# A change to a kernel

A Trainium2 kernel in raw Bass. Each change is traced through the code before it is run; then its result is given, and at the end why.

## The inputs

From the reference program:

~~~python
kernel_name = 'mk_flamingo_gated_d1_seqx_r8_5a0d71'
~~~

The reference program's inputs, by name, type and shape:

~~~text
x: float32 [32, 64, 512]
ctx_4096: float32 [32, 64, 512]
g_xattn: float32 [1]
g_ffn: float32 [1]
L0_xattn_Wq: float32 [64, 64]
L0_xattn_bq: float32 [64]
L0_xattn_Wk: float32 [64, 64]
L0_xattn_bk: float32 [64]
L0_xattn_Wv: float32 [64, 64]
L0_xattn_bv: float32 [64]
L0_xattn_Wo: float32 [64, 64]
L0_xattn_bo: float32 [64]
L0_ffn_W_res: float32 [16, 512]
L0_ffn_W_pre: float32 [4, 512]
L0_ffn_W_post: float32 [4, 512]
L0_ffn_H_res_base: float32 [4, 4]
L0_ffn_H_pre_base: float32 [4]
L0_ffn_H_post_base: float32 [4]
L0_ffn_gate: float32 [1]
L0_ffn_W_branch: float32 [128, 128]
~~~

## The kernel

This version passes the check below. Parts that the changes do not touch are left out, as marked.

~~~python
from contextlib import ExitStack
import numpy as np
import concourse.bass as bass
from concourse import mybir
F32 = mybir.dt.float32
BF16 = mybir.dt.bfloat16
ALU = mybir.AluOpType
ACT = mybir.ActivationFunctionType
AX = mybir.AxisListType
P = 128
B, C, T = 32, 64, 512
HEADS, WINDOW = 8, 16
HD = C // HEADS
SCALE = float(HD) ** -0.5
PAD = WINDOW // 2
U, V = 4, 4
TB = 32
NTB = T // TB
KW = 48
NBLK = NTB + 1
TP = NBLK * TB
VW = TB + 1
PAIRS = B // 2
GT = 4
NG = NTB // GT
GROUPS = PAIRS * NG
NS, DIM = 4, 128
NTOK = B * C
TILES = NTOK * NS // P
QT = P // TB
NLOG = NS * NS + 2 * NS
NCO = 2 * NS + 1
ITERS = 50
TAU = 0.1
LN_EPS = 1e-5
RMS_EPS = 1.1920929e-07
NEG = -1e30
LIFT = 2.0 ** 100
LN_LIFT = 100 * float(np.log(2.0))
C_BQ, C_BK, C_BV, C_BO, C_GX, C_GF, C_GATE, C_BASE = 0, 1, 2, 3, 4, 5, 6, 7
# ... lines 41 to 46 stand in the diff
    def at(self, off):
        return Step(self.i, self.c + off)
    def exists(self):
        return not self.fixed or 0 <= self.p < PAIRS
    @property
    def p(self):
        return self.i * 2 + self.c
    @property
    def b(self):
        return self.c % 2
    @property
    def uses(self):
        return self.i + (self.c // 2 + 1)
class Group:
    def __init__(self, step, g):
        self.step, self.g = step.at(g // NG), g % NG
    def at(self, off):
        return Group(self.step, self.g + off)
    def exists(self):
        return self.step.exists()
# ... lines 67 to 72 left out
def build(nc, x, ctxin, small, consts, w4, wl, wb, out, xn_dram, co_dram):
    with ExitStack() as ctx:
        def sb(name, shape, dt=F32):
# ... lines 76 to 78 left out
        def sem(name):
            return ctx.enter_context(nc.semaphore(name))
        def sem2(name):
            return [sem(f"{name}{b}") for b in range(2)]
        small_sb = sb("small_sb", [P, NSMALL])
        consts_sb = sb("consts_sb", [P, NCONST])
# ... lines 85 to 91 left out
        gains = sb("gains", [P, 8])
# ... lines 93 to 119 left out
        mv_all = sb("mv_all", [P, PAIRS, 2])
        xr = [sb(f"xr{b}", [P, QT, DIM]) for b in range(2)]
        xr_t = [sb(f"xr_t{b}", [P, QT * P]) for b in range(2)]
        z_all = sb("z_all", [P, PAIRS, QT * DIM])
        logit = sb("logit", [P, PAIRS, NLOG])
        s_ps = [pb(f"s_ps{b}", [P, 2, 512]) for b in range(2)]
# ... lines 126 to 135 left out
        q_mm, k_mm, v_mm, q_ev, k_ev, v_ev, vt = (sem(s) for s in ("q_mm", "k_mm", "v_mm", "q_ev", "k_ev", "v_ev", "vt"))
        sc, mx, hi, lo, sub, ex, tr, pv, dn, rd, ov, nrm = (
            sem(s) for s in ("sc", "mx", "hi", "lo", "sub", "ex", "tr", "pv", "dn", "rd", "ov", "nrm"))
        oc, wo, xres, x2_rdy = sem("oc"), sem("wo"), sem("xres"), sem("x2_rdy")
        st2_raw, st2, mvc, ln2_a, y2, nw2, xn2_rdy = (
            sem(s) for s in ("st2_raw", "st2", "mvc", "ln2_a", "y2", "nw2", "xn2_rdy"))
# ... lines 142 to 158 stand in the diff
        ctx_pair = ctxin.rearrange("(q b) c t -> q (b c) t", b=2)
        xn_pair = xn_dram.rearrange("(q r) n -> q r n", r=P)
        xn_tile = xn_dram.rearrange("(q t r) (j n) -> q (r j) t n", t=QT, r=TB, j=NS)
        def pick(ap, s):
            return ap[bass.ds(s.p, 1)].rearrange("a r n -> (a r) n")
        def pick_tile(ap, s):
            return ap[bass.ds(s.p, 1)].rearrange("a r t n -> (a r) t n")
        hbd = [sb(f"hbd{b}", [P, QT, TB, NS]) for b in range(2)]
        gbd = [sb(f"gbd{b}", [P, QT, TB, NS]) for b in range(2)]
        out_sb = [sb(f"out_sb{b}", [P, QT, DIM]) for b in range(2)]
        coef = sb("coef", [P, PAIRS, NS, NCO])
        crow = sb("crow", [P, PAIRS, QT * NCO])
        tok = sb("tok", [P, 8, PAIRS])
        gates = sb("gates", [P, PAIRS, 2, NS])
        gates_m = sb("gates_m", [P, 2, PAIRS, 2])
        m4 = sb("m4", [P, PAIRS, NS, NS])
        e4 = sb("e4", [P, PAIRS, NS, NS])
        sums = sb("sums", [P, PAIRS, NS])
# ... lines 177 to 186 stand in the diff
                sp.dma_start(consts_sb[:], consts).then_inc(w_ld, 16)
                sp.dma_start(w4_sb[:], w4).then_inc(w_ld, 16)
# ... lines 189 to 195 stand in the diff
                            sp.wait_ge(xn_rdy, s.p + 1)
                        sp.dma_start(x_in[s2.b][:], pick(x_pair, s2)).then_inc(x_ld[s2.b], 16)
                        if s.exists():
                            sp.wait_ge(v_mm, s.p + 1)
                            settle(sp)
                        sp.dma_start(ctx_in[s2.b][:], pick(ctx_pair, s2)).then_inc(c_ld[s2.b], 16)
                    if m1.exists():
                        if m1.at(-2).exists():
                            sp.wait_ge(x2_rdy, m1.p - 1)
                        sp.dma_start(x_res[m1.b][:], pick(x_pair, m1)).then_inc(r_ld[m1.b], 16)
                    if m2.exists():
                        sp.wait_ge(xn2_rdy, m2.p + 1)
                        sp.dma_start(pick(xn_pair, m2), xn2[m2.b][:]).then_inc(xn_st[m2.b], 16)
                    if m2.exists():
                        sp.wait_ge(xn_st[m2.b], m2.uses * 16)
                        settle(sp)
                        if m2.at(-2).exists():
                            sp.wait_ge(xt_mm, m2.p - 1)
                        sp.dma_start(xr[m2.b][:], pick_tile(xn_tile, m2)).then_inc(xr_ld[m2.b], 16)
                    if s1.exists():
                        sp.wait_ge(vt, s1.p + 1)
                        settle(sp)
                        last = Group(s1.at(-2), NG - 1)
                        if last.exists():
                            sp.wait_ge(pv, last.n + 1)
# ... lines 221 to 227 stand in the diff
                pe.wait_ge(const_rdy, 2)
                pe.wait_ge(zeroed, NZERO)
# ... lines 230 to 276 left out
                def logits(m):
# ... lines 278 to 282 left out
                    for j in range(NS):
                        mm = pe.matmul(b_ps[:, 0:NLOG], xr_t[m.b][:, j:QT * P:NS], wl_sb[:, j, :],
                                       start=(j == 0), stop=(j == NS - 1))
                    mm.then_inc(l_mm, 1)
                def branch(m, s1):
                    if s1.exists():
                        pe.wait_ge(q_ev, s1.p + 1)
                    for t in range(QT):
# ... lines 291 to 297 stand in the diff
                        if n.exists():
# ... lines 299 to 331 left out
                        if g == 3 and m1.exists():
                            pe.wait_ge(oc, m1.p + 1)
                            if s1.exists():
                                pe.wait_ge(k_ev, s1.p + 1)
# ... lines 336 to 342 stand in the diff
                v.tensor_copy(ident_bf[:], ident).then_inc(const_rdy, 1)
                v.tensor_copy(mask_bf[:], consts_sb[:, K_MASK:K_MASK + KW]).then_inc(const_rdy, 1)
# ... lines 345 to 355 left out
                v.reciprocal(gains[:, 7:8], gains[:, 6:7]).then_inc(vec_g, 1)
                v.wait_ge(vec_g, 2)
                v.tensor_tensor(gains[:, 4:5], gains[:, 7:8], gains[:, 1:2], ALU.mult).then_inc(vec_g, 1)
                v.wait_ge(vec_g, 3)
                v.tensor_tensor(gains[:, 5:6], gains[:, 1:2], gains[:, 4:5], ALU.subtract).then_inc(gain_rdy, 1)
                v.tensor_tensor(gains[:, 3:4], gains[:, 0:1], small_sb[:, C_BO:C_BO + 1], ALU.mult).then_inc(gain_rdy, 1)
# ... lines 362 to 368 stand in the diff
                        if g == 0 and m2.exists():
# ... lines 370 to 373 left out
                            v.scalar_tensor_tensor(x2[m2.b][:], b_ps[:], gains[:, 0:1], x_res[m2.b][:],
# ... lines 375 to 383 left out
                            v.tensor_copy(row(mv_all, m2), mv2[m2.b][:]).then_inc(mvc, 1)
                        if n.at(-2).exists():
                            m = n.at(-2)
                            v.wait_ge(ex, m.n + 1)
                            if m.at(-2).exists():
# ... lines 389 to 394 stand in the diff
                                v.wait_ge(lo, n.n - 1)
# ... lines 396 to 401 stand in the diff
                                v.wait_ge(wo, m1.p - 1)
                            v.transpose(o_c[m1.b][:], o_t[m1.b][:].rearrange("p a d -> p (a d)")).then_inc(oc, 1)
                        if g == 2 and s2.exists():
                            v.wait_ge(x_ld[s2.b], s2.uses * 16)
# ... lines 406 to 411 left out
                            settle(v)
                            v.bn_aggr(mv1[s2.b][:], stats1[:]).then_inc(st1, 1)
                        if g == 3 and s1.exists():
                            v.wait_ge(v_ev, s1.p + 1)
                            if m1.exists():
# ... lines 417 to 432 stand in the diff
                a.activation(gains[:, 0:1], small_sb[:, C_GX:C_GX + 1], ACT.Tanh).then_inc(act_g, 1)
                a.activation(gains[:, 1:2], small_sb[:, C_GF:C_GF + 1], ACT.Tanh).then_inc(act_g, 1)
                a.preload_act_table_set("natural_log_exp_and_others")
# ... lines 436 to 445 stand in the diff
                                a.wait_ge(sc, s1.at(-1).p * NG)
                            for u in range(U):
                                r = slice(TB * u, TB * u + TB)
                                ins = a.activation(q_bd[s1.b][r, :, u, :],
                                                   a_ps[r, :].rearrange("p (a t) -> p a t", t=TB),
                                                   ACT.Identity, bias=small_sb[r, C_BQ:C_BQ + 1])
# ... lines 452 to 455 left out
                        if g == 2 and s1.exists():
                            a.wait_ge(k_mm, s1.p + 1)
                            for h in range(V):
                                ins = a.activation(k_bd[s1.b][:, h, PAD:PAD + T], b_ps[:], ACT.Identity,
                                                   scale=head_mask[:, h:h + 1], bias=bk_head[:, h:h + 1])
                            ins.then_inc(k_ev, 1)
                        if g == 3 and s1.exists():
                            a.wait_ge(v_mm, s1.p + 1)
                            if s1.at(-2).exists():
# ... lines 465 to 470 stand in the diff
                            if m.at(-2).exists():
                                a.wait_ge(tr, m.n - 1)
# ... lines 473 to 478 stand in the diff
                                a.wait_ge(z_mm, m2.p - 1)
# ... lines 480 to 487 left out
                        if n.at(-3).exists():
# ... lines 489 to 493 left out
                            a.copy(den[m.b][:], o_all[:, :, :, TB]).then_inc(dn, 1)
                            if m.g == 0 and m.step.at(-2).exists():
                                a.wait_ge(oc, m.step.p - 1)
                            for h in range(V):
                                r = slice(TB * h, TB * h + TB)
                                dst = o_t[m.step.b][r, m.g * GT * U:(m.g + 1) * GT * U, :]
# ... lines 500 to 505 stand in the diff
                                a.wait_ge(xn_rdy, s.p + 1)
# ... lines 507 to 513 stand in the diff
                    pool.memset(t[:], 0.0).then_inc(zeroed, 1)
                pool.wait_ge(gain_rdy, 3)
                pool.wait_ge(zeroed, NZERO)
                def refine_and_apply(s, mv, ln, step, src, dst, done):
                    var, y, t = mv[:, 1:2], ln[:, 1:2], ln[:, 2:3]
                    settle(pool)
                    pool.tensor_scalar(t, var, LN_EPS, y, ALU.add, ALU.mult).then_inc(step, 1)
                    pool.wait_ge(step, s.p * 3 + 1)
                    settle(pool)
                    pool.tensor_scalar(ln[:, 3:4], t, y, -0.5, ALU.mult, ALU.mult).then_inc(step, 1)
                    pool.wait_ge(step, s.p * 3 + 2)
                    settle(pool)
                    pool.tensor_scalar(t, ln[:, 3:4], 1.5, y, ALU.add, ALU.mult).then_inc(step, 1)
# ... lines 527 to 533 stand in the diff
                        if n.exists():
                            pool.wait_ge(mx, n.n + 1)
                            if n.at(-2).exists():
                                pool.wait_ge(sub, n.n - 1)
                            settle(pool)
                            pool.tensor_copy(nm_hi[n.b][:], negmax[n.b][:]).then_inc(hi, 1)
                            pool.wait_ge(hi, n.n + 1)
                            pool.tensor_tensor(nm_lo[n.b][:], negmax[n.b][:], nm_hi[n.b][:],
                                               ALU.subtract).then_inc(lo, 1)
                        if n.at(-3).exists():
                            m = n.at(-3)
                            pool.wait_ge(ov, m.n + 1)
                            pool.wait_ge(rd, m.n + 1)
                            o = o_t[m.step.b][:, m.g * GT * U:(m.g + 1) * GT * U, :]
                            pool.tensor_tensor(o, o, rden[m.b][:].rearrange("p e u -> p (e u)").unsqueeze(2)
                                               .broadcast_to([P, GT * U, HD]), ALU.mult).then_inc(nrm, 1)
                        if g == 0 and m2.exists():
                            pool.wait_ge(y2, m2.p + 1)
                            if m2.at(-2).exists():
                                pool.wait_ge(xn_st[m2.b], (m2.uses - 1) * 16)
                            refine_and_apply(m2, mv2[m2.b], ln2[m2.b], nw2, x2[m2.b][:], xn2[m2.b][:], xn2_rdy)
                        if g == 1 and m1.exists():
                            pool.wait_ge(r_ld[m1.b], m1.uses * 16)
                            settle(pool)
                            pool.tensor_scalar(x_res[m1.b][:], x_res[m1.b][:], gains[:, 3:4], None,
                                               ALU.add).then_inc(xres, 1)
                        if g == 3 and s2.exists():
                            pool.wait_ge(y1, s2.p + 1)
# ... lines 562 to 780 stand in the diff
    from concourse.bass_utils import run_bass_kernel_spmd
# ... lines 782 to 814 left out
    xn_dram = nc.dram_tensor("xn_scratch", (NTOK, T), F32, kind="Internal").ap()
    co_dram = nc.dram_tensor("coef_scratch", (NTOK * NS, NCO), F32, kind="Internal").ap()
# ... lines 817 to 819 left out
~~~

## The check

Each version is built for the chip and then run in the instruction-level simulator with its race detector on. The run must end, and the outputs must be finite and agree with the reference within bounds. A version can fail by a data race, a semaphore race, a deadlock, NaN or inf, wrong values, a read of memory that it has not written, or a refusal by the build. The simulator fills memory that was never written with NaN and refuses most reads of bytes that still belong to an earlier tile.

## Change 1, to the kernel above

~~~diff
--- before.py
+++ after.py
@@ -41,6 +41,12 @@
 NSMALL = C_BASE + NLOG
 K_ID, K_MASK, K_TOK, K_HEAD = 0, P, P + KW, 2 * P + KW
 NCONST = K_HEAD + V
+BATCHES = ((0, 7), (7, PAIRS))
+FIRST_SINK = 5
+HALVES = 2 * (ITERS - 1)
+ROUNDS = (ITERS - 1) // BATCHES[0][1]
+assert ROUNDS * BATCHES[0][1] == ITERS - 1
+PER_GROUP = 4
 class Step:
     def __init__(self, i, c):
         self.i, self.c, self.fixed = i, c, isinstance(i, int)
@@ -142,17 +148,29 @@
         xt_mm, xt_ev, l_mm, l_ev, z_mm, z_ev = (sem(s) for s in ("xt_mm", "xt_ev", "l_mm", "l_ev", "z_mm", "z_ev"))
         def settle(eng):
             eng.sem_inc(settled, 1)
-        def run_pairs(eng, program):
+        def run_pairs(eng, program, prepare, wind_up):
             for i in (-1, 0, 1):
                 for c in range(2):
                     program(Step(i, c))
-            with eng.Fori(2, PAIRS // 2 - 1) as i:
+            with eng.Fori(2, FIRST_SINK) as i:
                 for c in range(2):
                     program(Step(i, c))
-            for i in (PAIRS // 2 - 1, PAIRS // 2):
+            prepare()
+            with eng.Fori(FIRST_SINK, PAIRS // 2 - 1) as i:
                 for c in range(2):
-                    program(Step(i, c))
+                    program(Step(i, c), sinking=True)
+            for c in range(2):
+                program(Step(PAIRS // 2 - 1, c), sinking=True)
+            program(Step(PAIRS // 2, 0))
+            wind_up()
+            program(Step(PAIRS // 2, 1))
             program(Step(PAIRS // 2 + 1, 0))
+        def nothing():
+            pass
+        class Half:
+            def __init__(self, group, k):
+                self.k = k
+                self.n = group.n * PER_GROUP + (k - 2 * FIRST_SINK * NG * PER_GROUP)
         def row(t, s):
             return t[:, bass.ds(s.p, 1), :].rearrange("p a n -> p (a n)")
         x_pair = x.rearrange("(q b) c t -> q (b c) t", b=2)
@@ -177,10 +195,164 @@
         lns = sb("lns", [P, PAIRS, NS])
         recs = sb("recs", [P, PAIRS, NS])
         vec_b, act_b, co_st, cr_ld = sem("vec_b"), sem("act_b"), sem("co_st"), sem("cr_ld")
-        red, lnd, rec, mul = sem2("red"), sem2("lnd"), sem2("rec"), sem2("mul")
+        red, lnd, rec, mul = ([sem(f"{s}{k}") for k in range(3)] for s in ("red", "lnd", "rec", "mul"))
         xr2_ld, out_st = sem2("xr2_ld"), sem2("out_st")
-        h_rdy, g_rdy, mix, out_rdy = sem("h_rdy"), sem("g_rdy"), sem("mix"), sem("out_rdy")
-        def stage_a(block):
+        h_rdy, out_rdy, g_rdy, mix = sem2("h_rdy"), sem2("out_rdy"), sem("g_rdy"), sem("mix")
+        def batch(k):
+            return slice(*BATCHES[k])
+        def size(g):
+            return g.stop - g.start
+        mid = (BATCHES[1][0] + BATCHES[1][1] + 1) // 2
+        streams = [batch(0), slice(BATCHES[1][0], mid), slice(mid, BATCHES[1][1])]
+        def over_j(t, g):
+            return t[:, g].unsqueeze(3).broadcast_to([P, size(g), NS, NS])
+        def over_i(t, g):
+            return t[:, g].unsqueeze(2).broadcast_to([P, size(g), NS, NS])
+        def cols(t, g):
+            return t[:, g].rearrange("p a i j -> p a j i")
+        def prepare_scalar(a, k):
+            g, done, seen = batch(k), [N_ACT * k], N_VEC * k
+            def answer(ins):
+                done[0] += 1
+                ins.then_inc(act_b, 1)
+                return done[0]
+            def after(name):
+                a.wait_ge(vec_b, seen + VB[name])
+            def ln_exp(src, bias):
+                a.wait_ge(act_b, answer(a.activation(tok[:, 0, g], src, ACT.Ln, bias=bias)))
+                answer(a.activation(tok[:, 1, g], tok[:, 0, g], ACT.Exp, scale=-0.5))
+            a.wait_ge(mvc, g.stop)
+            ln_exp(mv_all[:, g, 1], LN_EPS)
+            after("w")
+            ln_exp(tok[:, 7, g], 0.0)
+            after("gates_sub")
+            answer(a.activation(gates[:, g], gates[:, g], ACT.Exp))
+            after("z_sub")
+            answer(a.activation(e4[:, g], m4[:, g], ACT.Exp, scale=1.0 / TAU))
+            after("row_sum")
+            answer(a.activation(lns[:, g], sums[:, g], ACT.Ln))
+            after("col_sub")
+            answer(a.activation(e4[:, g], m4[:, g], ACT.Exp))
+            after("col_sum")
+            answer(a.activation(lns[:, g], sums[:, g], ACT.Ln))
+            after("col_ln")
+            answer(a.activation(m4[:, g], m4[:, g], ACT.Exp, bias=LN_LIFT))
+        def reciprocal_half(a, s, n):
+            g = streams[s]
+            a.wait_ge(red[s], n + 1)
+            a.activation(lns[:, g], sums[:, g], ACT.Ln, scale=1.0 / LIFT).then_inc(lnd[s], 1)
+            a.wait_ge(lnd[s], n + 1)
+            a.activation(recs[:, g], lns[:, g], ACT.Exp, scale=-1.0).then_inc(rec[s], 1)
+        def scale_half(v, s, n, parity):
+            g = streams[s]
+            v.wait_ge(rec[s], n + 1)
+            v.tensor_tensor(m4[:, g], m4[:, g], (over_i if parity else over_j)(recs, g), ALU.mult).then_inc(mul[s], 1)
+            v.wait_ge(mul[s], n + 1)
+            v.tensor_reduce(sums[:, g], m4[:, g] if parity else cols(m4, g), AX.X, ALU.add).then_inc(red[s], 1)
+        def linker(v, k):
+            n = [k]
+            def link(ins, name=None):
+                n[0] += 1
+                ins.then_inc(vec_b, 1)
+                v.wait_ge(vec_b, n[0])
+                assert name is None or VB[name] == (n[0] - 1) % N_VEC + 1, (name, n[0])
+            return link
+        def prepare_vector(v, k):
+            g, link = batch(k), linker(v, N_VEC * k)
+            m = size(g)
+            v.wait_ge(l_ev, g.stop)
+            v.wait_ge(mvc, g.stop)
+            def newton(arg, dst):
+                y, t, w = tok[:, 1, g], tok[:, 0, g], tok[:, 2, g]
+                link(v.tensor_tensor(t, arg, y, ALU.mult))
+                link(v.tensor_tensor(w, t, y, ALU.mult))
+                link(v.tensor_scalar(t, w, -0.5, 1.5, ALU.mult, ALU.add))
+                link(v.tensor_tensor(dst, t, y, ALU.mult))
+            rstd, rrms, std, diag, w = (tok[:, c, g] for c in (3, 4, 5, 6, 7))
+            var = mv_all[:, g, 1]
+            v.wait_ge(act_b, N_ACT * k + 2)
+            link(v.tensor_scalar(w, var, LN_EPS, None, ALU.add))
+            newton(w, rstd)
+            link(v.tensor_tensor(std, w, rstd, ALU.mult))
+            link(v.tensor_scalar(diag, std, gains[:, 5:6], None, ALU.add))
+            link(v.tensor_tensor(tok[:, 0, g], var, rstd, ALU.mult))
+            link(v.tensor_tensor(tok[:, 1, g], tok[:, 0, g], rstd, ALU.mult))
+            link(v.tensor_scalar(w, tok[:, 1, g], RMS_EPS, None, ALU.add), "w")
+            v.wait_ge(act_b, N_ACT * k + 4)
+            newton(w, rrms)
+            link(v.tensor_tensor(logit[:, g], logit[:, g], rrms.unsqueeze(2).broadcast_to([P, m, NLOG]), ALU.mult))
+            link(v.tensor_tensor(logit[:, g], logit[:, g], small_sb[:, C_BASE:C_BASE + NLOG].unsqueeze(1)
+                                 .broadcast_to([P, m, NLOG]), ALU.add))
+            gl = logit[:, g, NS * NS:].rearrange("p a (k n) -> p a k n", k=2)
+            gm0, gm1 = gates_m[:, 0, g], gates_m[:, 1, g]
+            link(v.tensor_reduce(gm0, gl, AX.X, ALU.max))
+            link(v.tensor_tensor(gates[:, g], gl, gm0.unsqueeze(3).broadcast_to([P, m, 2, NS]), ALU.subtract), "gates_sub")
+            zl = logit[:, g, 0:NS * NS].rearrange("p a (i j) -> p a i j", i=NS)
+            link(v.tensor_reduce(sums[:, g], zl, AX.X, ALU.max))
+            link(v.tensor_tensor(m4[:, g], zl, over_j(sums, g), ALU.subtract), "z_sub")
+            v.wait_ge(act_b, N_ACT * k + 5)
+            link(v.tensor_reduce(gm0, gates[:, g], AX.X, ALU.add))
+            link(v.reciprocal(gm1, gm0))
+            link(v.tensor_tensor(gates[:, g], gates[:, g], gm1.unsqueeze(3).broadcast_to([P, m, 2, NS]), ALU.mult))
+            link(v.tensor_scalar(gates[:, g, 1, :], gates[:, g, 1, :], gains[:, 1:2], None, ALU.mult))
+            v.wait_ge(act_b, N_ACT * k + 6)
+            link(v.tensor_reduce(sums[:, g], e4[:, g], AX.X, ALU.add), "row_sum")
+            v.wait_ge(act_b, N_ACT * k + 7)
+            m_rows = m4[:, g].rearrange("p a i j -> p (a i) j")
+            link(v.scalar_tensor_tensor(m_rows, m_rows, 1.0 / TAU, lns[:, g].rearrange("p a b -> p (a b)").unsqueeze(2)
+                                        .broadcast_to([P, m * NS, NS]), ALU.mult, ALU.subtract))
+            link(v.tensor_reduce(sums[:, g], cols(m4, g), AX.X, ALU.max))
+            link(v.tensor_tensor(m4[:, g], m4[:, g], over_i(sums, g), ALU.subtract), "col_sub")
+            v.wait_ge(act_b, N_ACT * k + 8)
+            link(v.tensor_reduce(sums[:, g], cols(e4, g), AX.X, ALU.add), "col_sum")
+            v.wait_ge(act_b, N_ACT * k + 9)
+            link(v.tensor_tensor(m4[:, g], m4[:, g], over_i(lns, g), ALU.subtract), "col_ln")
+            v.wait_ge(act_b, N_ACT * k + 10)
+            for s in (0,) if k == 0 else (1, 2):
+                v.tensor_reduce(sums[:, streams[s]], m4[:, streams[s]], AX.X, ALU.add).then_inc(red[s], 1)
+        def coefficients(v, k):
+            g, link = batch(k), linker(v, N_VEC * k + VB["col_ln"])
+            m = size(g)
+            shape = [P, m, NS, NS]
+            link(v.tensor_scalar(coef[:, g, :, 0:NS], cols(m4, g), 1.0 / LIFT, gains[:, 4:5], ALU.mult, ALU.mult))
+            dg = coef[:, g].rearrange("p a j k -> p a (j k)")[:, :, 0:NS * NCO:NCO + 1]
+            link(v.tensor_tensor(dg, dg, tok[:, 6, g].unsqueeze(2).broadcast_to([P, m, NS]), ALU.add))
+            link(v.tensor_tensor(coef[:, g, :, NS:2 * NS], gates[:, g, 0, :].unsqueeze(3).broadcast_to(shape),
+                                 gates[:, g, 1, :].unsqueeze(2).broadcast_to(shape), ALU.mult))
+            link(v.tensor_copy(coef[:, g, :, 2 * NS], mv_all[:, g, 0].unsqueeze(2).broadcast_to([P, m, NS])), "coef")
+        out_rows = out.rearrange("b c n -> (b c) n").rearrange("(q t r) (j n) -> q (r j) t n", t=QT, r=TB, j=NS)
+        m_ps = [s_ps[b][:, 0, :] for b in range(2)]
+        tok_mask = consts_sb[:, K_TOK:K_TOK + P].rearrange("p (t i) -> p t i", i=NS).unsqueeze(1)\
+            .broadcast_to([P, QT, TB, NS])
+        LO = BATCHES[1][0]
+        def run_batch(eng, program, k):
+            lo, hi = BATCHES[k]
+            first = 2 if k == 0 else lo + 2 + (lo % 2)
+            last = hi - hi % 2
+            for p in range(lo, first):
+                program(Step(p // 2, p % 2), k)
+            with eng.Fori(first // 2, last // 2) as i:
+                for c in range(2):
+                    program(Step(i, c), k)
+            for p in range(last, hi):
+                program(Step(p // 2, p % 2), k)
+        def coef_row(s, k):
+            return row(crow, s).rearrange("p (t k) -> p t k", k=NCO)[:, :, k:k + NS].unsqueeze(2)\
+                .broadcast_to([P, QT, TB, NS])
+        def spread(eng, s, dst, first, done):
+            if s.at(-2).exists():
+                eng.wait_ge(mix, s.p - 1)
+                settle(eng)
+            eng.tensor_tensor(dst[s.b][:], tok_mask, coef_row(s, first), ALU.mult).then_inc(done, 1)
+        def mean_add(eng, s, k):
+            eng.wait_ge(mix, s.p + 1)
+            if s.at(-2).exists():
+                eng.wait_ge(out_st[s.b], (s.uses - 1) * 16)
+            settle(eng)
+            mean = row(crow, s).rearrange("p (t k) -> p t k", k=NCO)[:, :, 2 * NS:NCO]
+            eng.tensor_tensor(out_sb[s.b][:], m_ps[s.b].rearrange("p (t n) -> p t n", t=QT),
+                              mean.broadcast_to([P, QT, DIM]), ALU.add).then_inc(out_rdy[k], 1)
+        with nc.Block() as block:
             @block.sync
             def _(sp):
                 sp.dma_start(small_sb[:], small).then_inc(w_ld, 16)
@@ -189,7 +361,7 @@
                 sp.dma_start(wl_sb[:], wl).then_inc(w_ld, 16)
                 sp.dma_start(wb_sb[:], wb).then_inc(w_ld, 16)
                 sp.wait_ge(zeroed, NZERO)
-                def pair(s):
+                def pair(s, sinking=False):
                     s2, s1, m1, m2 = s.at(2), s.at(1), s.at(-1), s.at(-2)
                     if s2.exists():
                         if s.exists():
@@ -221,7 +393,44 @@
                         for u in range(U):
                             r = slice(TB * u, TB * u + TB)
                             sp.dma_start(v_bd[s1.b][r, u, :, :], v_t[s1.b][r, :, :]).then_inc(vx[s1.b], 16)
-                run_pairs(sp, pair)
+                def relay(k):
+                    g = batch(k)
+                    rows_dram = co_dram[g.start * P * NS:g.stop * P * NS]
+                    sp.wait_ge(vec_b, N_VEC * k + VB["coef"])
+                    sp.dma_start(rows_dram.rearrange("(a p j) k -> p a (j k)", p=P, j=NS),
+                                 coef[:, g].rearrange("p a j k -> p a (j k)")).then_inc(co_st, 16)
+                    sp.wait_ge(co_st, 16 * (k + 1))
+                    sp.dma_start(crow[:, g].rearrange("p a (t k) -> p (a t) k", k=NCO),
+                                 rows_dram.rearrange("(t p) k -> p t k", p=P)).then_inc(cr_ld, 16)
+                def load_rows(s):
+                    sp.dma_start(xr[s.b][:], pick_tile(xn_tile, s)).then_inc(xr2_ld[s.b], 16)
+                def store(s, k):
+                    sp.wait_ge(out_rdy[k], s.p - (BATCHES[k][0] - 1))
+                    settle(sp)
+                    sp.dma_start(pick_tile(out_rows, s), out_sb[s.b][:]).then_inc(out_st[s.b], 16)
+                def turn(s, k):
+                    sp.wait_ge(mix, s.p - 1)
+                    settle(sp)
+                    load_rows(s)
+                    store(s.at(-2), k)
+                run_pairs(sp, pair, nothing, nothing)
+                relay(0)
+                sp.wait_ge(xt_mm, PAIRS)
+                for p in range(2):
+                    load_rows(Step(0, p))
+                with sp.Fori(1, 4) as i:
+                    for c in range(2):
+                        turn(Step(i, c), 0)
+                turn(Step(4, 0), 0)
+                relay(1)
+                with sp.Fori(4, PAIRS // 2 - 1) as i:
+                    for c in range(2):
+                        turn(Step(i, c + 1), 1)
+                turn(Step(PAIRS // 2 - 1, 1), 1)
+                for c in range(2):
+                    store(Step(PAIRS // 2 - 1, c), 1)
+                for s in out_st:
+                    sp.wait_ge(s, 16 * PAIRS // 2)
             @block.tensor
             def _(pe):
                 pe.wait_ge(w_ld, 16 * NLOAD)
@@ -291,7 +500,7 @@
                         mm = pe.matmul(a_ps[:, t * DIM:(t + 1) * DIM], xr_t[m.b][:, t * P:(t + 1) * P], wb_sb[:],
                                        start=True, stop=True)
                     mm.then_inc(z_mm, 1)
-                def pair(s):
+                def pair(s, sinking=False):
                     s1, m1, m2, m3 = s.at(1), s.at(-1), s.at(-2), s.at(-3)
                     for g in range(NG):
                         n = Group(s, g)
@@ -336,7 +545,25 @@
                             else:
                                 pe.wait_ge(l_ev, m3.p + 1)
                             pe.matmul(b_ps[:], w4_sb[:, 3, :], o_c[m1.b][:], start=True, stop=True).then_inc(wo, 1)
-                run_pairs(pe, pair)
+                run_pairs(pe, pair, nothing, nothing)
+                def mix_rows(s, k):
+                    pe.wait_ge(xr2_ld[s.b], s.uses * 16)
+                    pe.wait_ge(h_rdy[k], s.p - (BATCHES[k][0] - 1))
+                    pe.wait_ge(g_rdy, s.p + 1)
+                    if s.at(-2).exists():
+                        was = 0 if s.fixed and s.p - 2 < LO else k
+                        pe.wait_ge(out_rdy[was], s.p - (BATCHES[was][0] + 1))
+                    for t in range(QT):
+                        dst = m_ps[s.b][:, t * DIM:(t + 1) * DIM]
+                        pe.matmul(dst, hbd[s.b][:, t].rearrange("p a i -> p (a i)"), xr[s.b][:, t, :],
+                                  start=True, stop=False)
+                        mm = pe.matmul(dst, gbd[s.b][:, t].rearrange("p a i -> p (a i)"),
+                                       row(z_all, s)[:, t * DIM:(t + 1) * DIM], start=False, stop=True)
+                    mm.then_inc(mix, 1)
+                pe.wait_ge(ex, GROUPS)
+                pe.wait_ge(z_ev, PAIRS)
+                run_batch(pe, mix_rows, 0)
+                run_batch(pe, mix_rows, 1)
             @block.vector
             def _(v):
                 v.wait_ge(w_ld, 16 * NLOAD)
@@ -362,7 +589,7 @@
                 v.tensor_tensor(bk_head[:], head_mask, small_sb[:, C_BK:C_BK + 1].broadcast_to([P, V]),
                                 ALU.mult).then_inc(gain_rdy, 1)
                 v.wait_ge(gain_rdy, 3)
-                def pair(s):
+                def pair(s, sinking=False):
                     s2, s1, m1, m2, m3 = s.at(2), s.at(1), s.at(-1), s.at(-2), s.at(-3)
                     for g in range(NG):
                         n = Group(s, g)
@@ -389,6 +616,8 @@
                                 v.wait_ge(pv, m.n - 1)
                             v.transpose(prob_t[m.b][:].rearrange("p k e (a t) -> p k (e a) t", t=TB),
                                         prob[m.b][:].rearrange("p a (k s) -> p k a s", k=2)).then_inc(tr, 1)
+                        if sinking:
+                            scale_half(v, 0, Half(n, 0).n, 0)
                         if n.exists():
                             v.wait_ge(sc, n.n + 1)
                             if n.at(-2).exists():
@@ -396,6 +625,8 @@
                             v.tensor_reduce(negmax[n.b][:].rearrange("p (h a) -> p h a", h=2),
                                             s_ps[n.b][:, :, 0:2 * V * KW].rearrange("p h (a k) -> p h a k", k=KW),
                                             AX.X, ALU.max, negate=True).then_inc(mx, 1)
+                        if sinking:
+                            scale_half(v, 0, Half(n, 1).n, 1)
                         if g == 3 and m1.exists():
                             v.wait_ge(nrm, m1.p * NG + NG)
                             if m1.at(-2).exists():
@@ -417,16 +648,44 @@
                                 v.wait_ge(vx[s1.b], (s1.uses - 1) * 16 * U)
                             v.transpose(v_t[s1.b][:, :, 0:TB], v_sb[s1.b][:].rearrange("p (a t) -> p a t", t=TB))\
                                 .then_inc(vt, 1)
+                        if sinking:
+                            scale_half(v, 0, Half(n, 2).n, 0)
                         if n.at(-3).exists():
                             m = n.at(-3)
                             v.wait_ge(dn, m.n + 1)
                             if m.at(-2).exists():
                                 v.wait_ge(nrm, m.n - 1)
                             v.reciprocal(rden[m.b][:], den[m.b][:]).then_inc(rd, 1)
+                        if sinking:
+                            scale_half(v, 0, Half(n, 3).n, 1)
                         if g == 0 and m3.exists():
                             v.wait_ge(l_mm, m3.p + 1)
                             v.tensor_copy(row(logit, m3), b_ps[:, 0:NLOG]).then_inc(l_ev, 1)
-                run_pairs(v, pair)
+                IN_STEPS = (PAIRS - 2 * FIRST_SINK) * NG * PER_GROUP
+                def wind_up():
+                    for n in range(IN_STEPS, HALVES):
+                        scale_half(v, 0, n, n % 2)
+                    v.wait_ge(red[0], HALVES + 1)
+                    coefficients(v, 0)
+                run_pairs(v, pair, lambda: prepare_vector(v, 0), wind_up)
+                prepare_vector(v, 1)
+                def sink_and_mix(s, k):
+                    with v.Fori(0, ROUNDS) as it:
+                        for parity in range(2):
+                            for stream in (1, 2):
+                                scale_half(v, stream, (it + s.p * ROUNDS) * 2 + parity, parity)
+                    mean_add(v, s, 0)
+                run_batch(v, sink_and_mix, 0)
+                for s in (1, 2):
+                    v.wait_ge(red[s], HALVES + 1)
+                coefficients(v, 1)
+                def mix_second(s, k):
+                    spread(v, s, hbd, 0, h_rdy[1])
+                    if not (s.fixed and s.p == LO):
+                        mean_add(v, s.at(-1), 1)
+                v.wait_ge(cr_ld, 32)
+                run_batch(v, mix_second, 1)
+                mean_add(v, Step(PAIRS // 2 - 1, 1), 1)
             @block.scalar
             def _(a):
                 a.wait_ge(w_ld, 16 * NLOAD)
@@ -436,10 +695,12 @@
                 a.activation(gains[:, 2:3], small_sb[:, C_GATE:C_GATE + 1], ACT.Exp, scale=-1.0).then_inc(act_g, 1)
                 a.wait_ge(zeroed, NZERO)
                 a.wait_ge(gain_rdy, 3)
-                def pair(s):
+                def pair(s, sinking=False):
                     s2, s1, m2, m3 = s.at(2), s.at(1), s.at(-2), s.at(-3)
                     for g in range(NG):
                         n = Group(s, g)
+                        if sinking:
+                            reciprocal_half(a, 0, Half(n, 0).n)
                         if g == 1 and s1.exists():
                             a.wait_ge(q_mm, s1.p + 1)
                             if s1.at(-2).exists():
@@ -465,6 +726,8 @@
                                 a.wait_ge(vt, s1.p - 1)
                             a.activation(v_sb[s1.b][:, PAD:PAD + T], a_ps[:], ACT.Identity,
                                          bias=small_sb[:, C_BV:C_BV + 1]).then_inc(v_ev, 1)
+                        if sinking:
+                            reciprocal_half(a, 0, Half(n, 1).n)
                         if n.at(-1).exists():
                             m = n.at(-1)
                             a.wait_ge(sub, m.n + 1)
@@ -473,6 +736,8 @@
                             a.activation(prob[m.b][:, :, 0:KW],
                                          s_ps[m.b][:, :, 0:2 * V * KW].rearrange("p h (a k) -> p h a k", k=KW),
                                          ACT.Exp, scale=SCALE).then_inc(ex, 1)
+                        if sinking:
+                            reciprocal_half(a, 0, Half(n, 2).n)
                         if g == 3 and m2.exists():
                             a.wait_ge(xt_mm, m2.p + 1)
                             if m2.at(-2).exists():
@@ -500,6 +765,8 @@
                                 ins = a.copy(dst.rearrange("p (e u) d -> p e u d", u=U),
                                              o_all[r, :, :, h * HD:(h + 1) * HD])
                             ins.then_inc(ov, 1)
+                        if sinking:
+                            reciprocal_half(a, 0, Half(n, 3).n)
                         if g == 2 and s2.exists():
                             a.wait_ge(st1, s2.p + 1)
                             if s.exists():
@@ -507,7 +774,16 @@
                             a.activation(ln1[s2.b][:, 0:1], mv1[s2.b][:, 1:2], ACT.Ln, bias=LN_EPS).then_inc(ln1_a, 1)
                             a.wait_ge(ln1_a, s2.p + 1)
                             a.activation(ln1[s2.b][:, 1:2], ln1[s2.b][:, 0:1], ACT.Exp, scale=-0.5).then_inc(y1, 1)
-                run_pairs(a, pair)
+                IN_STEPS = (PAIRS - 2 * FIRST_SINK) * NG * PER_GROUP
+                def wind_up():
+                    for n in range(IN_STEPS, HALVES):
+                        reciprocal_half(a, 0, n)
+                run_pairs(a, pair, lambda: prepare_scalar(a, 0), wind_up)
+                prepare_scalar(a, 1)
+                with a.Fori(0, HALVES // 2) as it:
+                    for parity in range(2):
+                        for s in (1, 2):
+                            reciprocal_half(a, s, it * 2 + parity)
             @block.gpsimd
             def _(pool):
                 for t in q_bd + v_bd + v_sb + prob:
@@ -527,7 +803,7 @@
                     pool.wait_ge(step, s.p * 3 + 3)
                     settle(pool)
                     pool.tensor_scalar(dst, src, mv[:, 0:1], t, ALU.subtract, ALU.mult).then_inc(done, 1)
-                def pair(s):
+                def pair(s, sinking=False):
                     s2, m1, m2 = s.at(2), s.at(-1), s.at(-2)
                     for g in range(NG):
                         n = Group(s, g)
@@ -562,219 +838,15 @@
                             if s.exists():
                                 pool.wait_ge(q_mm, s.p + 1)
                             refine_and_apply(s2, mv1[s2.b], ln1[s2.b], nw1, x_in[s2.b][:], xn[s2.b][:], xn_rdy)
-                run_pairs(pool, pair)
-        def stage_b(block):
-            def flat(t):
-                return t[:].rearrange("p a b -> p (a b)")
-            var, mean = mv_all[:, :, 1], mv_all[:, :, 0]
-            @block.scalar
-            def _(a):
-                done = [0]
-                def answer(ins):
-                    done[0] += 1
-                    ins.then_inc(act_b, 1)
-                    return done[0]
-                def after(n):
-                    a.wait_ge(vec_b, n)
-                def ln_exp(src, bias):
-                    a.wait_ge(act_b, answer(a.activation(tok[:, 0, :], src, ACT.Ln, bias=bias)))
-                    answer(a.activation(tok[:, 1, :], tok[:, 0, :], ACT.Exp, scale=-0.5))
-                ln_exp(var, LN_EPS)
-                after(VB["w"])
-                ln_exp(tok[:, 7, :], 0.0)
-                after(VB["gates_sub"])
-                answer(a.activation(gates[:], gates[:], ACT.Exp))
-                after(VB["z_sub"])
-                answer(a.activation(e4[:], m4[:], ACT.Exp, scale=1.0 / TAU))
-                after(VB["row_sum"])
-                answer(a.activation(lns[:], sums[:], ACT.Ln))
-                after(VB["col_sub"])
-                answer(a.activation(e4[:], m4[:], ACT.Exp))
-                after(VB["col_sum"])
-                answer(a.activation(lns[:], sums[:], ACT.Ln))
-                after(VB["col_ln"])
-                answer(a.activation(m4[:], m4[:], ACT.Exp, bias=LN_LIFT))
-                with a.Fori(0, ITERS - 1) as it:
-                    for half in range(2):
-                        for h in range(2):
-                            g = slice(h * PAIRS // 2, (h + 1) * PAIRS // 2)
-                            a.wait_ge(red[h], it * 2 + (half + 1))
-                            a.activation(lns[:, g, :], sums[:, g, :], ACT.Ln, scale=1.0 / LIFT).then_inc(lnd[h], 1)
-                            a.wait_ge(lnd[h], it * 2 + (half + 1))
-                            a.activation(recs[:, g, :], lns[:, g, :], ACT.Exp, scale=-1.0).then_inc(rec[h], 1)
-            @block.vector
-            def _(v):
-                n = [0]
-                def link(ins, name=None):
-                    n[0] += 1
-                    ins.then_inc(vec_b, 1)
-                    v.wait_ge(vec_b, n[0])
-                    assert name is None or VB[name] == n[0], (name, n[0])
-                def newton(arg, dst):
-                    y, t, w = tok[:, 1, :], tok[:, 0, :], tok[:, 2, :]
-                    link(v.tensor_tensor(t, arg, y, ALU.mult))
-                    link(v.tensor_tensor(w, t, y, ALU.mult))
-                    link(v.tensor_scalar(t, w, -0.5, 1.5, ALU.mult, ALU.add))
-                    link(v.tensor_tensor(dst, t, y, ALU.mult))
-                v.wait_ge(act_b, 2)
-                vare, rstd, rrms, std, diag, w = (tok[:, k, :] for k in (2, 3, 4, 5, 6, 7))
-                link(v.tensor_scalar(w, var, LN_EPS, None, ALU.add))
-                newton(w, rstd)
-                link(v.tensor_tensor(std, w, rstd, ALU.mult))
-                link(v.tensor_scalar(diag, std, gains[:, 5:6], None, ALU.add))
-                link(v.tensor_tensor(tok[:, 0, :], var, rstd, ALU.mult))
-                link(v.tensor_tensor(tok[:, 1, :], tok[:, 0, :], rstd, ALU.mult))
-                link(v.tensor_scalar(w, tok[:, 1, :], RMS_EPS, None, ALU.add), "w")
-                v.wait_ge(act_b, 4)
-                newton(w, rrms)
-                link(v.tensor_tensor(logit[:], logit[:], rrms.unsqueeze(2).broadcast_to([P, PAIRS, NLOG]), ALU.mult))
-                link(v.tensor_tensor(logit[:], logit[:], small_sb[:, C_BASE:C_BASE + NLOG].unsqueeze(1)
-                                     .broadcast_to([P, PAIRS, NLOG]), ALU.add))
-                gl = logit[:, :, NS * NS:].rearrange("p a (k n) -> p a k n", k=2)
-                link(v.tensor_reduce(gates_m[:, 0], gl, AX.X, ALU.max))
-                link(v.tensor_tensor(gates[:], gl, gates_m[:, 0].unsqueeze(3).broadcast_to([P, PAIRS, 2, NS]),
-                                     ALU.subtract), "gates_sub")
-                zl = logit[:, :, 0:NS * NS].rearrange("p a (i j) -> p a i j", i=NS)
-                rows = [P, PAIRS, NS, NS]
-                def over_j(t):
-                    return t[:].unsqueeze(3).broadcast_to(rows)
-                def over_i(t):
-                    return t[:].unsqueeze(2).broadcast_to(rows)
-                def cols(t):
-                    return t[:].rearrange("p a i j -> p a j i")
-                link(v.tensor_reduce(sums[:], zl, AX.X, ALU.max))
-                link(v.tensor_tensor(m4[:], zl, over_j(sums), ALU.subtract), "z_sub")
-                v.wait_ge(act_b, 5)
-                link(v.tensor_reduce(gates_m[:, 0], gates[:], AX.X, ALU.add))
-                link(v.reciprocal(gates_m[:, 1], gates_m[:, 0]))
-                link(v.tensor_tensor(gates[:], gates[:], gates_m[:, 1].unsqueeze(3).broadcast_to([P, PAIRS, 2, NS]),
-                                     ALU.mult))
-                link(v.tensor_scalar(gates[:, :, 1, :], gates[:, :, 1, :], gains[:, 1:2], None, ALU.mult))
-                v.wait_ge(act_b, 6)
-                link(v.tensor_reduce(sums[:], e4[:], AX.X, ALU.add), "row_sum")
-                v.wait_ge(act_b, 7)
-                link(v.scalar_tensor_tensor(m4[:].rearrange("p a i j -> p (a i) j"),
-                                            m4[:].rearrange("p a i j -> p (a i) j"), 1.0 / TAU,
-                                            flat(lns).unsqueeze(2).broadcast_to([P, PAIRS * NS, NS]),
-                                            ALU.mult, ALU.subtract))
-                link(v.tensor_reduce(sums[:], cols(m4), AX.X, ALU.max))
-                link(v.tensor_tensor(m4[:], m4[:], over_i(sums), ALU.subtract), "col_sub")
-                v.wait_ge(act_b, 8)
-                link(v.tensor_reduce(sums[:], cols(e4), AX.X, ALU.add), "col_sum")
-                v.wait_ge(act_b, 9)
-                link(v.tensor_tensor(m4[:], m4[:], over_i(lns), ALU.subtract), "col_ln")
-                v.wait_ge(act_b, 10)
-                halves = [slice(h * PAIRS // 2, (h + 1) * PAIRS // 2) for h in range(2)]
-                half_rows = [P, PAIRS // 2, NS, NS]
-                def row_sum(g):
-                    return v.tensor_reduce(sums[:, g, :], m4[:, g], AX.X, ALU.add)
-                def col_sum(g):
-                    return v.tensor_reduce(sums[:, g, :], m4[:, g].rearrange("p a i j -> p a j i"), AX.X, ALU.add)
-                for h in range(2):
-                    row_sum(halves[h]).then_inc(red[h], 1)
-                with v.Fori(0, ITERS - 1) as it:
-                    for h in range(2):
-                        g = halves[h]
-                        v.wait_ge(rec[h], it * 2 + 1)
-                        v.tensor_tensor(m4[:, g], m4[:, g], recs[:, g, :].unsqueeze(3).broadcast_to(half_rows),
-                                        ALU.mult).then_inc(mul[h], 1)
-                        v.wait_ge(mul[h], it * 2 + 1)
-                        col_sum(g).then_inc(red[h], 1)
-                    for h in range(2):
-                        g = halves[h]
-                        v.wait_ge(rec[h], it * 2 + 2)
-                        v.tensor_tensor(m4[:, g], m4[:, g], recs[:, g, :].unsqueeze(2).broadcast_to(half_rows),
-                                        ALU.mult).then_inc(mul[h], 1)
-                        v.wait_ge(mul[h], it * 2 + 2)
-                        row_sum(g).then_inc(red[h], 1)
-                link(v.tensor_scalar(coef[:, :, :, 0:NS], cols(m4), 1.0 / LIFT, gains[:, 4:5], ALU.mult, ALU.mult))
-                dg = coef[:].rearrange("p a j k -> p a (j k)")[:, :, 0:NS * NCO:NCO + 1]
-                link(v.tensor_tensor(dg, dg, diag.unsqueeze(2).broadcast_to([P, PAIRS, NS]), ALU.add))
-                link(v.tensor_tensor(coef[:, :, :, NS:2 * NS], gates[:, :, 0, :].unsqueeze(3).broadcast_to(rows),
-                                     gates[:, :, 1, :].unsqueeze(2).broadcast_to(rows), ALU.mult))
-                link(v.tensor_copy(coef[:, :, :, 2 * NS], mean.unsqueeze(2).broadcast_to([P, PAIRS, NS])), "coef")
-            @block.sync
-            def _(sp):
-                sp.wait_ge(vec_b, VB["coef"])
-                sp.dma_start(co_dram.rearrange("(a p j) k -> p a (j k)", p=P, j=NS),
-                             coef[:].rearrange("p a j k -> p a (j k)")).then_inc(co_st, 16)
-                sp.wait_ge(co_st, 16)
-                sp.dma_start(crow[:].rearrange("p a (t k) -> p (a t) k", k=NCO),
-                             co_dram.rearrange("(t p) k -> p t k", p=P)).then_inc(cr_ld, 16)
-                sp.wait_ge(cr_ld, 16)
-        def stage_c(block):
-            out_tile = out.rearrange("(q e) (t c) (j n) -> q e t c j n", e=2, t=2, j=NS)
-            out_rows = out.rearrange("b c n -> (b c) n").rearrange("(q t r) (j n) -> q (r j) t n", t=QT, r=TB, j=NS)
-            m_ps = [s_ps[b][:, 0, :] for b in range(2)]
-            def run_all(eng, program):
-                for c in range(2):
-                    program(Step(0, c))
-                with eng.Fori(1, PAIRS // 2) as i:
-                    for c in range(2):
-                        program(Step(i, c))
-            @block.sync
-            def _(sp):
-                def pair(s):
-                    if s.at(-2).exists():
-                        sp.wait_ge(mix, s.p - 1)
-                    sp.dma_start(xr[s.b][:], pick_tile(xn_tile, s)).then_inc(xr2_ld[s.b], 16)
-                run_all(sp, pair)
-                sp.wait_ge(out_st[0], 16 * PAIRS // 2)
-                sp.wait_ge(out_st[1], 16 * PAIRS // 2)
-            @block.scalar
-            def _(a):
-                def pair(s):
-                    a.wait_ge(out_rdy, s.p + 1)
-                    a.dma_start(pick_tile(out_rows, s), out_sb[s.b][:]).then_inc(out_st[s.b], 16)
-                run_all(a, pair)
-            tok_mask = consts_sb[:, K_TOK:K_TOK + P].rearrange("p (t i) -> p t i", i=NS).unsqueeze(1)\
-                .broadcast_to([P, QT, TB, NS])
-            def coef_row(s, k):
-                return row(crow, s).rearrange("p (t k) -> p t k", k=NCO)[:, :, k:k + NS].unsqueeze(2)\
-                    .broadcast_to([P, QT, TB, NS])
-            @block.vector
-            def _(v):
-                def mean_add(s):
-                    v.wait_ge(mix, s.p + 1)
-                    if s.at(-2).exists():
-                        v.wait_ge(out_st[s.b], (s.uses - 1) * 16)
-                    mean = row(crow, s).rearrange("p (t k) -> p t k", k=NCO)[:, :, 2 * NS:NCO]
-                    v.tensor_tensor(out_sb[s.b][:], m_ps[s.b].rearrange("p (t n) -> p t n", t=QT),
-                                    mean.broadcast_to([P, QT, DIM]), ALU.add).then_inc(out_rdy, 1)
-                def pair(s):
-                    if s.at(-2).exists():
-                        v.wait_ge(mix, s.p - 1)
-                    v.tensor_tensor(hbd[s.b][:], tok_mask, coef_row(s, 0), ALU.mult).then_inc(h_rdy, 1)
-                    if s.at(-1).exists():
-                        mean_add(s.at(-1))
-                run_all(v, pair)
-                mean_add(Step(PAIRS // 2 - 1, 1))
-            @block.gpsimd
-            def _(pool):
-                def pair(s):
-                    if s.at(-2).exists():
-                        pool.wait_ge(mix, s.p - 1)
-                    pool.tensor_tensor(gbd[s.b][:], tok_mask, coef_row(s, NS), ALU.mult).then_inc(g_rdy, 1)
-                run_all(pool, pair)
-            @block.tensor
-            def _(pe):
-                def pair(s):
-                    pe.wait_ge(xr2_ld[s.b], s.uses * 16)
-                    pe.wait_ge(h_rdy, s.p + 1)
-                    pe.wait_ge(g_rdy, s.p + 1)
-                    if s.at(-2).exists():
-                        pe.wait_ge(out_rdy, s.p - 1)
-                    for t in range(QT):
-                        dst = m_ps[s.b][:, t * DIM:(t + 1) * DIM]
-                        pe.matmul(dst, hbd[s.b][:, t].rearrange("p a i -> p (a i)"), xr[s.b][:, t, :],
-                                  start=True, stop=False)
-                        mm = pe.matmul(dst, gbd[s.b][:, t].rearrange("p a i -> p (a i)"),
-                                       row(z_all, s)[:, t * DIM:(t + 1) * DIM], start=False, stop=True)
-                    mm.then_inc(mix, 1)
-                run_all(pe, pair)
-        for stage in (stage_a, stage_b, stage_c):
-            with nc.Block() as block:
-                stage(block)
+                run_pairs(pool, pair, nothing, nothing)
+                def mix_first(s, k):
+                    spread(pool, s, hbd, 0, h_rdy[0])
+                    spread(pool, s, gbd, NS, g_rdy)
+                pool.wait_ge(cr_ld, 16)
+                run_batch(pool, mix_first, 0)
+                pool.wait_ge(cr_ld, 32)
+                run_batch(pool, lambda s, k: spread(pool, s, gbd, NS, g_rdy), 1)
+N_VEC, N_ACT = 34, 10
 VB = {"w": 10, "gates_sub": 18, "z_sub": 20, "row_sum": 25, "col_sub": 28, "col_sum": 29, "col_ln": 30, "coef": 34}
 def kernel(**inputs):
     import concourse.bacc as bacc
~~~

### Trace

1. The hunks, in order.
 - Constants: BATCHES (0,7),(7,16), FIRST_SINK 5, HALVES 98, ROUNDS 7, PER_GROUP 4.
 - `run_pairs` gains `prepare`, `wind_up` and `sinking`; class `Half` is new.
 - `red, lnd, rec, mul` become three each; `h_rdy` and `out_rdy` become two.
 - `prepare_scalar`, `prepare_vector`, `coefficients`, `run_batch` and `spread` are new, and `mean_add` now takes the engine and the batch. They work on slices of tok, gates, m4, e4, sums, lns, coef and crow.
 - There is one Block in place of three, so two barriers between stages go.
 - Sync gains `relay`, `turn` and `store`. PE gains `mix_rows`.
 - Vector and scalar take Sinkhorn halves inside pair steps, then tails. Pool gains `mix_first`.
 - The old stages b and c are removed.

2. Step coverage. `run_pairs` runs p=-2..3, Fori(2,5) p=4..9, prepare, Fori(5,7) p=10..13 sinking, fixed p=14,15 sinking, p=16, wind_up, p=17, p=18. No p is missed or doubled.

3. Half numbering. The offset is 2·5·4·4=160. With Group.n as step p times NG plus g (defined in an omitted line, but used so by `nrm`), the first is 40·4+0-160=0. A middle one is p=12, g=1, k=2: 196+2-160=38. The last is 63·4+3-160=95. IN_STEPS=(16-10)·16=96, wind_up does 96 and 97, and HALVES=98. Parities 0,1,0,1 match over_j then column sum, over_i then row sum, as in the removed loop.

4. Are the batch 0 inputs ready at prepare? Vector has done p=9, so m3=6 gives l_ev=7 and m2=7 gives mvc=8. Its waits ask for 7 and 7. Scalar waits mvc≥7. Later steps write logit rows and mv_all rows from 7 up, disjoint from slice 0:7.

5. Link counts. w: 1+4+1+1+1+1+1=10. Second newton 14, logit 16, gm0 17, gates_sub 18, sums 19, z_sub 20, gates 21..24, row_sum 25, then 26, 27, col_sub 28, col_sum 29, col_ln 30, coefficients 31..34. Batch 1 starts at 34 and ends at 68; (68-1)%34+1=34 satisfies the assertion. Scalar answers number 2,4,5,6,7,8,9,10, the thresholds vector waits for.

6. Hazards inside one stream. Vector multiplies after rec≥n+1, waits mul≥n+1, then reduces into sums with red. Scalar waits red≥n+1, writes lns, waits lnd, writes recs. Does scalar overwrite recs while vector reads it? The next Exp follows red, which follows the wait on mul. Does vector overwrite sums under Ln? rec follows the wait on lnd. Does the next multiply overtake the reduce? It waits for a rec that descends from that reduce's red. The Trainium skill warns that the drain does not make same-engine reads safe; here the mul and lnd waits cover them.

7. Can interleaving lock scalar and vector? In group n, scalar order is recip0, q/k/v evacuations, recip1, exp(n-1), recip2, later copies of n-3, recip3. Vector order is transpose(n-2), scale0, max(n), scale1, oc and vt, scale2, rden(n-3), scale3.
 - recip1 needs scale0, which needs ex(n-2) from the previous scalar group.
 - recip2 needs scale1, behind max(n), which needs sc(n). PE needs no later part of scalar group n for that on the printed waits.
 - recip3 needs scale2, behind vt at g=3. That needs v_ev, which scalar issues before recip1.
 - oc sits behind scale1, needing recip1 behind v_mm. PE's wait on oc precedes only `wo`, the last PE work in the pair, so v_mm is issued earlier.
 - rden(n-3) needs dn, before recip3 on scalar and after recip2; vector has given scale1 by then.
 - ln1 on scalar at g=2 needs st1, which vector issues before scale2.
 PE lines 299-331 are left out, so its inner order is taken only from these ends. No cycle appears.

8. Wind-up. Both engines do 96 and 97 between p=16 and p=17. Vector waits red[0]≥99: one initial reduction plus 98. coefficients(0) then raises vec_b to 34.

9. Relay. 7·128·4=3584 rows go out, co_st≥16·(k+1) is awaited, then crow comes back. Pool waits cr_ld≥16. Could the second load meet that wait? relay(1) follows turn(8), which needs mix≥7, which needs pool past 16. That question ends in an ordering.

10. Removed barriers. xr reload waits xt_mm≥16. PE waits ex≥GROUPS before writing s_ps; ex descends from vector's max through sub. z_all is covered by z_ev≥16. mean_add's crow read is ordered through cr_ld, h_rdy and mix. Pool's consts_sb read follows gain_rdy, which follows vector's w_ld wait.

11. Stage c, batch 0. run_batch gives 0,1; Fori(1,3) 2..5; 6. Sync loads 0,1, then turns 2..7 and 8, storing 0..6. Vector runs (it+p·7)·2+parity: 0..13 at p=0 and 84..97 at p=6, in scalar's order parity then stream. Streams are 7:12 and 12:16; their first reductions are issued when k=1. mean_add(2) waits out_st[0]≥16, right for store 0.

12. Hand-over at p=7. first=10, so fixed 7,8,9 then Fori(5,8) 10..15. PE p=7: xr2_ld[1]≥64 (loads 1,3,5,7), h_rdy[1]≥1, g_rdy≥8, out_rdy[0]≥6. p=8: out_rdy[0]≥7, all seven. p=9: out_rdy[1]≥1, for pair 7. Vector's spread(7) into hbd[1] waits mix≥6, after PE's read of pair 5, itself written by pool; both write orders hold. mean_add(7) through s.at(-1) of Step(4,0) has c=-1, b=1, uses=4, so out_st[1]≥48 (stores 1,3,5), issued before relay(1).

13. Sync tail. Step(i,c+1) for i=4..6 gives p=9..14, storing 7..12; then p=15 stores 13; then 14,15. Final waits are 128 on each out_st. store thresholds k=1: p-6, so 1 at 7 and 9 at 15, matching nine mean_adds. Does relay(1) block something it needs? It needs coefficients(1), hence mean_adds 0..6, hence mix 7; loads 0..8 and stores 0..6 are already out. spread(15) waits mix≥14 and mean_add(14) follows it, so the end drains.

14. Banks and legality. m_ps[0] and m_ps[1] lie in separate s_ps tiles; PE refills one only after out_rdy. Pool's `spread` touches hbd, gbd, crow and tok_mask, all SBUF, and the Trainium skill forbids it PSUM. All new operands are slices of the old ones, and no buffer is added; six semaphores are.

15. Weighing. The riskiest new access is the hand-over of hbd and s_ps between batches, closed by `eng.wait_ge(mix, s.p - 1)` and the `was` wait. What stays open is the unprinted PE order of step 7, and loop values built from two nested registers. No fault is found; the forecast is a pass.

Verdict before the run: it passes the check (chance of passing: 85 in 100).

### Result

The version passed the check.

## Why change 1 passed

A near version was refused by the build:

~~~text
ValueError: I-5522 (InstTensorTensor): ins[0], tensor 's_ps0', is in PSUM, which the Pool engine (nc.gpsimd) cannot read or write, and the compiler refuses it. Issue this instruction on nc.vector or nc.scalar, or give it a tensor in SBUF
  line 843, in _: run_batch(pool, mix_first, 0)
  line 331, in run_batch: program(Step(p // 2, p % 2), k)
  line 841, in mix_first: mean_add(pool, s.at(-1), 0)
  line 351, in mean_add: eng.tensor_tensor(out_sb[s.b][:], m_ps[s.b].rearrange("p (t n) -> p t n", t=QT),
~~~

From that version to this one:

~~~diff
--- before.py
+++ after.py
@@ -45,4 +45,6 @@
 FIRST_SINK = 5
 HALVES = 2 * (ITERS - 1)
+ROUNDS = (ITERS - 1) // BATCHES[0][1]
+assert ROUNDS * BATCHES[0][1] == ITERS - 1
 PER_GROUP = 4
 class Step:
@@ -668,8 +670,11 @@
                 run_pairs(v, pair, lambda: prepare_vector(v, 0), wind_up)
                 prepare_vector(v, 1)
-                with v.Fori(0, HALVES // 2) as it:
-                    for parity in range(2):
-                        for s in (1, 2):
-                            scale_half(v, s, it * 2 + parity, parity)
+                def sink_and_mix(s, k):
+                    with v.Fori(0, ROUNDS) as it:
+                        for parity in range(2):
+                            for stream in (1, 2):
+                                scale_half(v, stream, (it + s.p * ROUNDS) * 2 + parity, parity)
+                    mean_add(v, s, 0)
+                run_batch(v, sink_and_mix, 0)
                 for s in (1, 2):
                     v.wait_ge(red[s], HALVES + 1)
@@ -838,9 +843,6 @@
                     spread(pool, s, hbd, 0, h_rdy[0])
                     spread(pool, s, gbd, NS, g_rdy)
-                    if s.at(-1).exists():
-                        mean_add(pool, s.at(-1), 0)
                 pool.wait_ge(cr_ld, 16)
                 run_batch(pool, mix_first, 0)
-                mean_add(pool, Step((LO - 1) // 2, (LO - 1) % 2), 0)
                 pool.wait_ge(cr_ld, 32)
                 run_batch(pool, lambda s, k: spread(pool, s, gbd, NS, g_rdy), 1)
~~~

The easiest place to break was the batch 0 output add. `mean_add` reads `m_ps[s.b]`, a view of `s_ps`, which is in PSUM, so it must stay off Pool. Here `mix_first` does only two `spread` calls, whose operands `tok_mask`, `crow`, `hbd` and `gbd` are in SBUF. The add is issued on Vector by `mean_add(v, s, 0)` in `sink_and_mix`.

The near version called `mean_add(pool, s.at(-1), 0)` in `mix_first`. The build refused its tensor_tensor because `ins[0]`, `s_ps0`, is in PSUM. The rule comes from the message and from the Trainium skill's PSUM page.

Moving the add to Vector puts it among the Sinkhorn halves. `ROUNDS` is 49/7 = 7, asserted exact. `(it + s.p * ROUNDS) * 2 + parity` gives 0..13 at pair 0 and 84..97 at pair 6, the order in which Scalar's single loop of 49 answers. Each add waits `mix >= s.p + 1`. Neither PE nor Pool needs batch 1 coefficients for batch 0, so the waits close no cycle. At the hand-over `was` makes PE wait for `out_rdy[0]` at 7 for pair 8, and for `out_rdy[1]` at 1 for pair 9.

On a chip. No chip run of this version is shown, and a pass in the simulator leaves that open.

The trace in hindsight. The forecast was right. Step 14 decided the legality point: Pool is left with SBUF operands only. Steps 11 to 13 close the split loop, the hand-over and the sync tail. Step 7 rests on left-out PE lines, in particular where `v_mm` is issued relative to the wait on `oc`; the run that ended settles that no deadlock arises in the simulator. Step 3 takes `Group.n` from its use, since the definition is not printed. The doubt in step 15 about values built from two nested loop registers is settled by the build and the matching outputs.

To carry over. When a helper that takes the engine as an argument is reused for another engine, trace every operand through its views to its memory, since a slice such as `m_ps` hides PSUM, which Pool cannot access. If the work then moves into another engine's split loop, recount the loop index over all the pieces against the partner engine.
